# A change to a kernel

A Trainium2 kernel in raw Bass for eight cores. Each change is traced through the code before it is run; then its result is given, and at the end why.

## The inputs

From the reference program:

~~~python
kernel_name = 'mk_metaformer_d1_conv_nhwc512_r4_8652d1'
~~~

The reference program's inputs, by name, type and shape, before any split over the cores:

~~~text
x: float32 [32, 56, 56, 128]
L0_conv_w1: float32 [1, 1, 128, 64]
L0_conv_g1: float32 [64]
L0_conv_b1: float32 [64]
L0_conv_m1: float32 [64]
L0_conv_v1: float32 [64]
L0_conv_w2: float32 [3, 3, 2, 64]
L0_conv_g2: float32 [64]
L0_conv_b2: float32 [64]
L0_conv_m2: float32 [64]
L0_conv_v2: float32 [64]
L0_conv_w3: float32 [1, 1, 64, 128]
L0_conv_g3: float32 [128]
L0_conv_b3: float32 [128]
L0_conv_m3: float32 [128]
L0_conv_v3: float32 [128]
L0_ffn_Wa: float32 [3, 40, 40]
L0_ffn_ba: float32 [3, 40]
L0_ffn_Ws: float32 [3, 40, 40]
L0_ffn_bs: float32 [3, 40]
~~~

## The kernel

This version passes the check below. Parts that the changes do not touch are left out, as marked.

~~~python
from contextlib import ExitStack
import numpy as np
import concourse.bass as bass
from concourse import mybir
F32 = mybir.dt.float32
BF16 = mybir.dt.bfloat16
ALU = mybir.AluOpType
ACT = mybir.ActivationFunctionType
AX_X = mybir.AxisListType.X
P = 128
CORES = 8
BATCH_ALL, HEIGHT, WIDTH, C = 32, 56, 56, 128
BATCH = BATCH_ALL // CORES
CM = 64
HALF = CM // 2
PAIRS = BATCH // 2
NJ, NQ = 7, 8
NPAIR = (NJ + 1) // 2
NK, NO = 4, 2
RING = HEIGHT // (NK * NO)
GROUPS = PAIRS * RING
NT = NJ * P
NH = NT // NO
WPAD = 2
WROW = NJ * NQ * 2
WSLOT = WPAD + WROW
WLEN = RING * NK * WSLOT + 2 * WPAD
WIN_ROWS = (1, 2, 0, 3)
GE = 40
UNITS = 3
U0 = GE + 1
U1 = GE + 2
FW = 32
FB = UNITS * FW
NB = 3
NOUT = 6
H1_COL = (0, 3 * P, 2 * P)
YROWS = 32
YSTEP = 11
NIBBLE = 16
BN_EPS = 0.001
LN1_EPS, LN2_EPS = 1e-6, 1e-5
ROUND = float(2 ** 23)
BIG = float(2 ** 100)
F_NIB, F_HI, F_MID, F_LO, F_ONE, F_OFF = 0, 9, 15, 19, 21, 24
BEHIND = 5
ACT_TILES, ACT_FIRST, FIRST = 3, 2, 5
LAST_FREE = 3
FIRST_TILES = 4
WARM = 8
KEEP_WARM = 5
STEPS = GROUPS + 12
FILLED, FEATURED, DRAINS, LAST_ROWS, LAST_CONV = 6, 9, 14, 17, 19
N_VAR = 1
N_LN = N_VAR + 4
N_RS = 3
N_FEAT = 17
F_READ = 5
N_PICK = 2
N_POST = 8
K_ID, K_W16, K_IOTA, K_EPS, K_NHALF, K_PART = 0, 128, 176, 192, 206, 207
K_END = K_PART + 3
E_BN = K_END
E_W1 = E_BN + 4 * 4
EARLY = E_W1 + CM
L_V2 = 0
L_W3 = L_V2 + 2 * 3 * 2 * HALF
L_L0 = L_W3 + C
L_L1 = L_L0 + 2 * 2 * U0
L_L2 = L_L1 + 2 * UNITS * U1
LATE = L_L2 + (2 * NB - 1) * YROWS
def build(nc, x, early, late, out):
    ctx = ExitStack()
    with ctx:
        def sb(name, shape, dt=F32):
            return ctx.enter_context(nc.sbuf_tensor(name, shape, dt))
        def sem(name):
            return ctx.enter_context(nc.semaphore(name))
        early_sb = sb("early_sb", [P, EARLY])
        late_sb = sb("late_sb", [P, LATE])
        kc = early_sb[:, 0:K_END]
        bn_sb = early_sb[:, E_BN:E_W1].rearrange("p (n s) -> p n s", s=4)
        w1_sb = early_sb[:, E_W1:EARLY]
        v2_sb = late_sb[:, L_V2:L_W3].rearrange("p (h d m) -> p h d m", h=2, d=3)
        w3_raw = late_sb[:, L_W3:L_L0]
        l0_raw = late_sb[0:FB, L_L0:L_L1]
        l1_sb = late_sb[0:UNITS * U0, L_L1:L_L2].rearrange("p (s n) -> p s n", s=2)
        l2_sb = late_sb[0:UNITS * U1, L_L2:LATE].rearrange("p (b n) -> p b n", n=YROWS)
# ... lines 89 to 99 left out
        ident = kc[:, K_ID:K_ID + P]
        first_hit = kc[:, K_W16:K_W16 + 3 * NIBBLE]
        iota1 = kc[:, K_IOTA:K_IOTA + NIBBLE]
        eps = kc[:, K_EPS:K_EPS + 2 * NJ]
        neg_half = kc[:, K_NHALF:K_NHALF + 1]
# ... lines 105 to 123 left out
        flags = sb("flags", [P, NJ, 64], BF16)
        hits = sb("hits", [P, NJ, 3 * NIBBLE], BF16)
        first_bf = sb("first_bf", [P, 3 * NIBBLE], BF16)
        best = sb("best", [P, NJ, 3])
        some = sb("some", [P, NJ, 3])
# ... lines 129 to 133 left out
        yt_sb = sb("yt_sb", [NB * YROWS, P])
        both = sb("both", [P, 2, NJ, 3, 2])
        ysel = sb("ysel", [P, 2, NJ, 3])
        yclip = sb("yclip", [P, 2, NJ, 3])
        active = sb("active", [P, 2, NJ])
        yround = sb("yround", [P, 2, NJ, 2])
        target = sb("target", [P, 2, NJ, 2])
        hot = sb("hot", [P, 2, NJ, 2, NIBBLE])
        pt = ctx.enter_context(nc.psum_tensor("pt", [P, 1024], F32))
        p3 = ctx.enter_context(nc.psum_tensor("p3", [P, 1024], F32))
        p1 = ctx.enter_context(nc.psum_tensor("p1", [P, 512], F32))
        p2 = ctx.enter_context(nc.psum_tensor("p2", [P, 512], F32))
        ph0 = ctx.enter_context(nc.psum_tensor("ph0", [P, 512], F32))
        pm = ctx.enter_context(nc.psum_tensor("pm", [P, 512], F32))
        pyt = p1[0:NB * YROWS, 0:P]
        py = pt[:, NT:NT + NB * YROWS]
# ... lines 150 to 185 left out
        z_act_ready = sem("z_act_ready")
        pick_steps = sem("pick_steps")
        post_steps = [sem(f"post_steps{n}") for n in range(2)]
        BN3_DIAG = 3
        CONV3_SETUP = BN3_DIAG + 1 + 2 * NO
        N_SETUP = CONV3_SETUP + 9 + UNITS + 2
        N_BN = 5
        N_CLEARED = 7
        BN_SCALE1, BN_SCALE2, BN_SCALE3 = 0, 2, 3
        def at(g, count, stage, *part):
            if 0 <= g < count:
                stage(g, *part)
        def act_tiles(g):
            return ACT_FIRST if 1 <= g < FIRST else ACT_TILES
        def feature_rows(g):
            return (p2 if g >= GROUPS - LAST_FREE else ph0)[0:FB, 0:NB * P // 2].bitcast(BF16)
        def layer0_bank(g, c):
            if c == 2 and g == GROUPS - 1:
                return p3[:, 0:512]
            return p3[:, 512:1024] if c == 1 and g >= GROUPS - LAST_FREE else ph0
        def layer1_rows(g, c):
            if g == GROUPS - 1:
                bank, first, n = ((p2, 2 * P, 2 * P), (pm, 2 * P, 2 * P), (ph0, 0, P))[c]
            else:
                bank, first, n = ((p1, 0, 2 * P), (pm, 2 * P, 2 * P), (pm, P, P))[c]
            return bank[0:UNITS * U1, first:first + n]
        with nc.Block() as block:
            @block.sync
            def _(sp):
                def load(g):
                    pair, v = divmod(g, RING)
                    if g >= RING:
                        sp.wait_ge(x1_steps, 2 * (g - RING + 1))
                    if g == 0:
                        sp.dma_start(x_sb[:, v, 0:FIRST_TILES].rearrange("p j c -> p (j c)"), x[g, :, 0:C * FIRST_TILES]).then_inc(x_begun, 16)
                        sp.dma_start(x_sb[:, v, FIRST_TILES:NJ].rearrange("p j c -> p (j c)"), x[g, :, C * FIRST_TILES:NT]).then_inc(x_loaded[v], 16)
                        return
                    if g == 1:
                        sp.wait_ge(x_begun, 16)
                    elif g < 5:
                        sp.wait_ge(x_loaded[g - 2], 16)
                    if g == 4:
                        sp.dma_start(late_sb[:], late).then_inc(late_loaded, 16)
                    sp.dma_start(x_sb[:, v].rearrange("p j c -> p (j c)"), x[g]).then_inc(x_loaded[v], 16)
                def copy_rows(g):
                    pair, v = divmod(g, RING)
                    sp.wait_ge(win_ready, 2 * g + 2)
                    k = NK * v
                    n = NK - 1 if v == RING - 1 else NK
                    sp.dma_start(win[CM:CM + HALF, :, WSLOT * (k + 1):WSLOT * (k + 1 + n)],
                                 win[HALF:CM, :, WSLOT * k:WSLOT * (k + n)]).then_inc(rows_copied[v], 16)
                    n = 1 if v == 0 else 0
                    sp.dma_start(win[CM + HALF:P, :, WSLOT * (k - 1 + n):WSLOT * (k + NK - 1)],
                                 win[0:HALF, :, WSLOT * (k + n):WSLOT * (k + NK)]).then_inc(rows_copied[v], 16)
                def store(g):
                    pair, v = divmod(g, RING)
                    sp.wait_ge(post_steps[g % 2], N_POST * (g // 2 + 1))
                    sp.dma_start(out[g], o_sb[:, v].rearrange("p j c -> p (j c)")).then_inc(out_stored[v], 16)
                for step in range(STEPS):
                    if step < FILLED:
                        at(step, GROUPS, load)
                        at(step - 4, GROUPS, copy_rows)
                    elif step < DRAINS:
                        at(step - 4, GROUPS, copy_rows)
                        at(step, GROUPS, load)
                        at(step - 11, GROUPS, store)
                    else:
                        at(step - 4, GROUPS, copy_rows)
                        at(step - 11, GROUPS, store)
                for v in range(RING):
                    sp.wait_ge(out_stored[v], 16 * PAIRS)
            @block.tensor
            def _(pe):
                def warm_up(_):
                    for n in range(WARM):
                        nc.tensor.matmul(pm[:].rearrange("p (n c) -> p n c", c=P), ones[:], ones[:, None, :].to_broadcast([P, 4, P]),
                                         start=True, stop=True)
                def keep_warm(_):
                    nc.tensor.matmul(pm[:, 0:2 * P].rearrange("p (n c) -> p n c", c=P), ones[:], ones[:, None, :].to_broadcast([P, 2, P]),
                                     start=True, stop=True)
                pe.wait_ge(rings_cleared, 1)
                warm_up(0)
                pe.wait_ge(early_loaded, 16)
                def spread_conv3(_):
                    pe.wait_ge(setup_steps, BN3_DIAG)
                    nc.tensor.matmul(p3[:, 0:2 * C], ones[:], diag[:], start=True, stop=True).then_inc(bn3_psum, 1)
                def transpose(g):
                    v = g % RING
                    pe.wait_ge(z_ready, g + 1)
                    pe.wait_ge(z_act_ready, g + 1)
                    if g >= 1:
                        pe.wait_ge(zt_ready, g)
                    shown = g - 8
                    if shown >= 0:
                        pe.wait_ge(pick_steps, N_PICK * shown + 1)
                    for j in range(NJ):
                        last = nc.tensor.transpose(pt[:, P * j:P * j + P], z_sb[:, v, j], ident)
                    last.then_inc(zt_psum, 1)
                def conv1(g):
# ... lines 285 to 288 left out
                    if g >= 6:
                        pe.wait_ge(h1_ready, 2 * (g - 6) + 1)
                    shown = min(g - 7, GROUPS - 1)
                    if shown >= 0:
                        pe.wait_ge(yt_ready, shown + 1)
# ... lines 294 to 322 left out
                def conv3(g):
                    v = g % RING
                    pe.wait_ge(h2_ready, 2 * (g + 1))
                    if g == 0:
                        pe.wait_ge(setup_steps, CONV3_SETUP)
                    if g >= 1:
                        pe.wait_ge(x1_steps, 2 * g - 1)
                    for j in range(NJ):
                        for o in range(NO):
                            last = nc.tensor.matmul(p3[CM * o:CM * o + CM, P * j:P * j + P], h2_sb[:, j, o], w3_sb[:, o],
                                                    start=True, stop=True)
                    last.then_inc(c3_psum, 1)
# ... lines 335 to 347 left out
                def cols(c):
                    return (0, 2 * P) if c < 2 else (2 * P, P)
# ... lines 350 to 365 left out
                def layer1(g, c):
                    if c == 0 and 1 <= g < GROUPS - 1:
                        pe.wait_ge(yt_ready, g)
                    if c == (2 if g == GROUPS - 1 else 1) and g >= 1:
                        pe.wait_ge(h1_ready, 2 * g)
                    pe.wait_ge(h0_ready, 3 * g + c + 1)
                    lo, n = cols(c)
                    for p in range(2):
                        last = nc.tensor.matmul(layer1_rows(g, c), l1_sb[:, p], h0_sb[:, c, n * p:n * p + n],
                                                start=(p == 0), stop=(p == 1))
                    last.then_inc(h1_psum, 1)
# ... lines 377 to 402 left out
                def outputs(g):
                    v = g % RING
                    pe.wait_ge(yt_ready, g + 1)
                    if g >= 1:
                        pe.wait_ge(pick_steps, N_PICK * (g - 1) + 1)
                    t = min(g + 7, GROUPS - 1)
                    if t >= 0:
                        pe.wait_ge(zt_ready, t + 1)
                    nc.tensor.transpose(py, yt_sb[:], ident[0:NB * YROWS, 0:NB * YROWS]).then_inc(y_psum, 1)
                for step in range(STEPS):
# ... lines 413 to 455 left out
                    elif step == LAST_CONV:
# ... lines 457 to 465 left out
                        at(step - 8, GROUPS, layer1, 1)
                    elif step == LAST_CONV + 1:
                        at(step - 8, GROUPS, layer0, 0)
                        at(step - 8, GROUPS, layer0, 1)
# ... lines 470 to 474 left out
                        at(step - 8, GROUPS, layer1, 1)
                    elif step == LAST_CONV + 2:
                        at(step - 8, GROUPS, features)
                        at(step - 9, GROUPS, layer1, 2)
# ... lines 479 to 485 left out
                        at(step - 8, GROUPS, layer1, 1)
                    elif step == LAST_CONV + 3:
                        layer2_last(0)
                        layer2_last(1)
                        at(step - 9, GROUPS, outputs)
            @block.scalar
            def _(act):
# ... lines 493 to 495 left out
                def zt_out(g):
                    v = g % RING
                    act.wait_ge(zt_psum, g + 1)
                    if g >= RING:
                        act.wait_ge(c1_psum, g - RING + 1)
                    nc.scalar.copy(zt_sb[:, v].rearrange("p j t -> p (j t)"), pt[:, 0:NT]).then_inc(zt_ready, 1)
# ... lines 502 to 515 left out
                def h2_out(g):
                    v = g % RING
                    act.wait_ge(c2_psum, g + 1)
                    if g >= 1:
                        act.wait_ge(c3_psum, g)
                    for o in range(NO):
                        rows = slice(CM * o, CM * o + CM)
                        nc.scalar.activation(h2_sb[rows, :, o].rearrange("p j (a k) -> p j a k", k=NK),
                                             p2[rows, 0:NH].rearrange("p (k j a) -> p j a k", k=NK, j=NJ), ACT.Relu,
                                             scale=bn_scale[rows, BN_SCALE2:BN_SCALE2 + 1],
                                             bias=bn_bias[rows, BN_SCALE2:BN_SCALE2 + 1]).then_inc(h2_ready, 1)
                def normalise_act(g, part):
                    v = g % RING
                    if part == 0:
                        act.wait_ge(rs_steps, N_RS * (g + 1))
                        if g >= RING:
                            act.wait_ge(x1_steps, 2 * (g - RING + 1))
                    for j in range(act_tiles(g) - 1) if part == 0 else range(act_tiles(g) - 1, act_tiles(g)):
                        last = nc.scalar.activation(z_sb[:, v, j], x_sb[:, v, j], ACT.Identity,
                                                    scale=rs_sb[:, v, 0, j:j + 1], bias=rs_sb[:, v, 1, j:j + 1])
                    if part == 1:
                        last.then_inc(z_act_ready, 1)
                def ft_out(g):
                    v = g % RING
                    act.wait_ge(ft_psum, g + 1)
                    if g >= 2:
                        act.wait_ge(h0_psum, 3 * (g - 1))
                    nc.scalar.copy(ft_sb[:, g % 2], feature_rows(g)).then_inc(ft_ready, 1)
                def h0_out(g, c):
                    v = g % RING
                    n = 4 * P if c < 2 else 2 * P
                    act.wait_ge(h0_psum, 3 * g + c + 1)
                    if g >= 1:
                        act.wait_ge(h1_psum, 3 * (g - 1) + c + 1)
                    nc.scalar.activation(h0_sb[:, c, 0:n], layer0_bank(g, c)[0:UNITS * U0, 0:n], ACT.Relu).then_inc(h0_ready, 1)
                def h1_out(g, part):
                    if g == GROUPS - 1:
                        bank, first, lo, n = ((p2, 2 * P, 0, 2 * P), (ph0, 0, 2 * P, P), (pm, 2 * P, 3 * P, 2 * P))[part]
                        act.wait_ge(h1_psum, 3 * g + part + 1)
                    else:
                        bank, first, lo, n = ((p1, 0, 0, 2 * P), (pm, P, 2 * P, 3 * P))[part]
                        act.wait_ge(h1_psum, 3 * g + (1, 3)[part])
                    if g >= 1:
                        act.wait_ge(yt_psum, g)
                    nc.scalar.activation(h1_sb[:, lo:lo + n], bank[0:UNITS * U1, first:first + n], ACT.Relu).then_inc(h1_ready, 1)
                def yt_out(g):
                    v = g % RING
                    act.wait_ge(yt_psum, g + 1)
                    if g >= 1:
                        act.wait_ge(y_psum, g)
                    nc.scalar.copy(yt_sb[:], pyt).then_inc(yt_ready, 1)
                def roots(n):
                    w = n % RING
                    act.wait_ge(ln_steps, N_LN * n + N_VAR)
                    nc.scalar.activation(std[:], veps[:, w], ACT.Sqrt).then_inc(std_ready, 1)
                for step in range(STEPS):
# ... lines 572 to 582 left out
                    elif step < LAST_ROWS:
# ... lines 584 to 598 left out
                        if step < LAST_ROWS - 1:
                            at(step - 8, GROUPS, h1_out, 1)
                    elif step < LAST_CONV:
                        at(step - 8, GROUPS, ft_out)
                        at(step - 5, GROUPS, h2_out)
# ... lines 604 to 609 left out
                        at(step - 8, GROUPS, h0_out, 2)
                    elif step == LAST_CONV:
                        at(step - 8, GROUPS, ft_out)
                        at(step - 9, GROUPS, h1_out, 1)
# ... lines 614 to 618 left out
                        at(step - 7, GROUPS, ft_out)
                    elif step == LAST_CONV + 1:
                        at(step - 2, GROUPS + BEHIND, roots)
                        at(step - 8, GROUPS, h0_out, 0)
# ... lines 623 to 626 left out
                        at(step - 8, GROUPS, h0_out, 2)
                    elif step == LAST_CONV + 2:
                        at(step - 8, GROUPS, ft_out)
                        at(step - 9, GROUPS, h1_out, 1)
# ... lines 631 to 636 left out
                        at(step - 8, GROUPS, h1_out, 2)
                    elif step == LAST_CONV + 3:
                        at(step - 9, GROUPS, yt_out)
            @block.gpsimd
            def _(pool):
                nc.gpsimd.memset(ones[:], 1.0).then_inc(rings_cleared, 1)
                pads = win[:, :, WSLOT:-WSLOT - 2 * WPAD].rearrange("p h (k a) -> p h k a", a=WSLOT)[:, :, :, 0:WPAD]
                nc.gpsimd.memset(pads, 0.0).then_inc(rings_cleared, 1)
                nc.gpsimd.memset(win[:, :, 0:WSLOT], 0.0).then_inc(rings_cleared, 1)
                nc.gpsimd.memset(win[:, :, -WSLOT - 2 * WPAD:], 0.0).then_inc(rings_cleared, 1)
                nc.gpsimd.memset(feat[:], 0.0).then_inc(rings_cleared, 1)
                nc.gpsimd.memset(h2_sb[:], 0.0).then_inc(rings_cleared, 1)
                nc.gpsimd.memset(l0_sb[:], 0.0).then_inc(rings_cleared, 1)
                pool.wait_ge(early_loaded, 16)
                gain, shift, mean, var = (bn_sb[:, n] for n in range(4))
                nc.gpsimd.tensor_scalar(bn_tmp[:], var, 1.0, BN_EPS, ALU.mult, ALU.add).then_inc(bn_folded, 1)
                pool.wait_ge(bn_folded, 1)
                nc.gpsimd.tensor_tensor(bn_bias[:], bn_tmp[:], neg_half.to_broadcast([P, 4]), ALU.pow).then_inc(bn_folded, 1)
                pool.wait_ge(bn_folded, 2)
                nc.gpsimd.tensor_tensor(bn_scale[:], bn_bias[:], gain, ALU.mult).then_inc(bn_folded, 1)
                pool.wait_ge(bn_folded, 3)
                nc.gpsimd.tensor_tensor(bn_tmp[:], bn_scale[:], mean, ALU.mult).then_inc(bn_folded, 1)
                pool.wait_ge(bn_folded, 4)
                nc.gpsimd.tensor_tensor(bn_bias[:], shift, bn_tmp[:], ALU.subtract).then_inc(bn_folded, 1)
                def scales(n):
                    w = n % RING
                    pool.wait_ge(ln_steps, N_LN * (n + 1))
                    nc.gpsimd.tensor_scalar(rs_sb[:, w, 3].rearrange("p (n j) -> p n j", n=2), stats[:, w, :, 0:NJ, 1], -1.0, 1.0,
                                            ALU.mult, ALU.mult).then_inc(rs_steps, 1)
                    nc.gpsimd.tensor_scalar(rs_sb[:, w, 2], rs_sb[:, w, 0], 1.0, 1.0, ALU.mult, ALU.add).then_inc(rs_steps, 1)
                    pool.wait_ge(rs_steps, N_RS * n + 1)
                    nc.gpsimd.tensor_tensor(rs_sb[:, w, 1], rs_sb[:, w, 0], rs_sb[:, w, 3], ALU.mult).then_inc(rs_steps, 1)
                def base_pool(g, part):
                    v = g % RING
                    w = (v + BEHIND) % RING
                    if part == 0:
                        pool.wait_ge(rs_steps, N_RS * (g + BEHIND + 1))
                        pool.wait_ge(feat_steps, N_FEAT * g + F_READ)
                    half = NJ // 2
                    for j in range(half) if part == 0 else range(half, NJ):
                        last = nc.gpsimd.tensor_scalar(o_sb[:, v, j], o_sb[:, v, j], rs_sb[:, w, 2, NJ + j:NJ + j + 1],
                                                       rs_sb[:, w, 1, NJ + j:NJ + j + 1], ALU.mult, ALU.add)
                    if part == 1:
                        last.then_inc(base_ready, 1)
                def normalise(g):
                    v = g % RING
                    pool.wait_ge(rs_steps, N_RS * (g + 1))
                    if g >= RING:
                        pool.wait_ge(x1_steps, 2 * (g - RING + 1))
                    pool.nop(nofuse=True)
                    for j in range(act_tiles(g), NJ):
                        last = nc.gpsimd.tensor_scalar(z_sb[:, v, j], x_sb[:, v, j], rs_sb[:, v, 0, j:j + 1],
                                                       rs_sb[:, v, 1, j:j + 1], ALU.mult, ALU.add)
                    last.then_inc(z_ready, 1)
                for step in range(STEPS):
                    if step < FILLED:
                        at(step, GROUPS + BEHIND, scales)
                        at(step, GROUPS, normalise)
                    elif step < DRAINS:
                        at(step - 8, GROUPS, base_pool, 1)
                        at(step, GROUPS + BEHIND, scales)
                        at(step, GROUPS, normalise)
                        at(step - 7, GROUPS, base_pool, 0)
                    elif step == DRAINS:
                        at(step - 8, GROUPS, base_pool, 1)
                        at(step, GROUPS + BEHIND, scales)
                        at(step - 7, GROUPS, base_pool, 0)
                        at(step - 7, GROUPS, base_pool, 1)
                    else:
                        at(step, GROUPS + BEHIND, scales)
                        if step < DRAINS + 3:
                            for part in range(2):
                                base_pool(2 * step - 22, part)
                            for part in range(2):
                                base_pool(2 * step - 21, part)
                        else:
                            at(step - 5, GROUPS, base_pool, 0)
                            at(step - 5, GROUPS, base_pool, 1)
            @block.vector
            def _(dve):
                nc.vector.memset(warm[:], 1.0).then_inc(warm_ready, 1)
                nc.vector.memset(stats[:], 0.0).then_inc(setup_steps, 1)
                dve.wait_ge(setup_steps, 1)
                def fold_conv3(_):
                    dve.wait_ge(bn_folded, N_BN)
                    nc.vector.tensor_scalar(diag[:, 0:C], ident, bn_scale[:, BN_SCALE3:BN_SCALE3 + 1], None, ALU.mult).then_inc(setup_steps, 1)
                    nc.vector.tensor_scalar(diag[:, C:2 * C], ident, bn_bias[:, BN_SCALE3:BN_SCALE3 + 1], None, ALU.mult).then_inc(setup_steps, 1)
                def split_conv3(_):
                    k = BN3_DIAG
                    dve.wait_ge(late_loaded, 16)
                    dve.wait_ge(rings_cleared, N_CLEARED)
                    dve.wait_ge(bn3_psum, 1)
                    nc.vector.tensor_tensor(w3_sb[:], w3_raw[:, None, :].to_broadcast([P, NO, C]),
                                            p3[:, None, 0:C].to_broadcast([P, NO, C]), ALU.mult).then_inc(setup_steps, 1)
                    dve.wait_ge(setup_steps, k + 1)
                    for o in range(NO):
                        row = CM * (1 - o)
                        nc.vector.tensor_copy(w3_sb[row:row + 1, o], p3[row:row + 1, C:2 * C]).then_inc(setup_steps, 1)
                        nc.vector.memset(h2_sb[row:row + 1, :, o], 1.0).then_inc(setup_steps, 1)
                def split_layer0(_):
                    k = CONV3_SETUP
                    nc.vector.tensor_copy(ident_bf[:], ident).then_inc(setup_steps, 1)
                    nc.vector.tensor_copy(first_bf[:], first_hit).then_inc(setup_steps, 1)
                    dve.wait_ge(rings_cleared, N_CLEARED)
                    ones_cols = feat[:].rearrange("p v (t f) -> p v t f", f=FW)[:, :, 0:NJ, F_ONE:F_ONE + 3]
# ... lines 742 to 747 left out
                    dve.wait_ge(setup_steps, k + 4)
                    nc.vector.tensor_tensor(wide[:], src, part[:, 0], ALU.subtract).then_inc(setup_steps, 1)
                    dve.wait_ge(setup_steps, k + 5)
                    nc.vector.tensor_copy(part[:, 1], wide[:]).then_inc(setup_steps, 1)
                    dve.wait_ge(setup_steps, k + 6)
                    nc.vector.tensor_tensor(part[:, 2], wide[:], part[:, 1], ALU.subtract).then_inc(setup_steps, 1)
                    dve.wait_ge(setup_steps, k + 7)
                    nc.vector.tensor_scalar(wide[:], part[:, 0], pick[0], None, ALU.mult).then_inc(setup_steps, 1)
                    dve.wait_ge(setup_steps, k + 8)
                    nc.vector.scalar_tensor_tensor(wide[:], part[:, 1], pick[1], wide[:], ALU.mult, ALU.add).then_inc(setup_steps, 1)
                    dve.wait_ge(setup_steps, k + 9)
                    to = [(FW * t, l0_sb[FW * t:FW * t + FW, 0:2, :, U0 * t:U0 * t + U0].rearrange("p a s n -> p (a s) n"), 0, 4) for t in range(UNITS)]
                    to += [(0, l0_sb[0:FW, 2, :, U0 * a:U0 * a + U0], 2 * a, 2) for a in range(2)]
                    for row, dst, first, n in to:
                        rows, cols = slice(row, row + FW), slice(U0 * first, U0 * (first + n))
                        nc.vector.scalar_tensor_tensor(dst, part[rows, 2, cols].rearrange("p (s n) -> p s n", n=U0), pick[2][rows],
                                                       wide[rows, cols].rearrange("p (s n) -> p s n", n=U0),
                                                       ALU.mult, ALU.add).then_inc(setup_steps, 1)
                def pair_of(tiles, i):
                    if 2 * i + 1 < NJ:
                        return tiles[:, 2 * i:2 * i + 2].rearrange("p t c -> p c t")
                    return tiles[:, 2 * i, :, None].to_broadcast([P, C, 2])
                def stats1(g, i):
                    pair, v = divmod(g, RING)
                    if g == 0 and i == 0:
                        dve.wait_ge(x_begun, 16)
                    if i == (FIRST_TILES // 2 if g == 0 else 0):
                        dve.wait_ge(x_loaded[v], 16 * (pair + 1))
                    last = nc.vector.bn_stats(stats[:, v, 0, 2 * i:2 * i + 2].rearrange("p t s -> p (t s)"), pair_of(x_sb[:, v], i))
                    if i == NPAIR - 1:
                        last.then_inc(stats1_taken, 1)
                def stats2(g, i):
                    v = g % RING
                    if i == 0:
                        dve.wait_ge(x1_steps, 2 * (g + 1))
                    last = nc.vector.bn_stats(stats[:, (v + BEHIND) % RING, 1, 2 * i:2 * i + 2].rearrange("p t s -> p (t s)"),
                                              pair_of(o_sb[:, v], i))
                    if i == NPAIR - 1:
                        last.then_inc(stats2_taken, 1)
                def moments(n):
                    w = n % RING
                    if n == 0:
                        dve.wait_ge(early_loaded, 16)
                    dve.wait_ge(stats1_taken, min(n, GROUPS - 1) + 1)
                    if n >= BEHIND:
                        dve.wait_ge(stats2_taken, n - BEHIND + 1)
                    if n >= RING:
                        dve.wait_ge(z_ready, n - RING + 1)
                        dve.wait_ge(z_act_ready, n - RING + 1)
                    nc.vector.scalar_tensor_tensor(veps[:, w].rearrange("p (n j) -> p n j", n=2), stats[:, w, :, 0:NJ, 2], 1.0 / C,
                                                   eps.rearrange("p (n j) -> p n j", n=2), ALU.mult, ALU.add).then_inc(ln_steps, 1)
                def inverse(n, part):
                    w = n % RING
# ... lines 801 to 810 left out
                    else:
                        dve.wait_ge(ln_steps, k + 3)
                        old = n - RING - BEHIND
                        if old >= 0:
                            dve.wait_ge(base_ready, old + 1)
                        nc.vector.scalar_tensor_tensor(rs_sb[:, w, 0], near_one[:], 1.5, inv[:], ALU.add, ALU.mult).then_inc(ln_steps, 1)
                def residual(g, part):
                    pair, v = divmod(g, RING)
                    z = z_sb[:, v].rearrange("p j c -> p (j c)")
                    if part == 0:
                        dve.wait_ge(c3_psum, g + 1)
                        nc.vector.tensor_tensor(z, p3[:, 0:NT], z, ALU.add).then_inc(x1_steps, 1)
                    else:
                        dve.wait_ge(x1_steps, 2 * g + 1)
                        if g >= RING:
                            dve.wait_ge(out_stored[v], 16 * pair)
                        nc.vector.scalar_tensor_tensor(o_sb[:, v].rearrange("p j c -> p (j c)"), z, 0.0, x_sb[:, v].rearrange("p j c -> p (j c)"),
                                                       ALU.max, ALU.add).then_inc(x1_steps, 1)
                def features(g, part):
                    v = g % RING
# ... lines 831 to 834 left out
                    def spread(ap, n):
                        return ap[:, :, :, None].to_broadcast([P, NJ, ap.shape[2], n])
                    def each(ap, n):
                        return ap[:, :, None].to_broadcast([P, NJ, n])
                    if part == 0:
                        dve.wait_ge(ln_steps, N_LN * (g + BEHIND + 1))
                        nc.vector.tensor_tensor(tvar[:], veps[:, w, NJ:], rs_sb[:, w, 0, NJ:], ALU.mult).then_inc(feat_steps, 1)
                        nc.vector.scalar_tensor_tensor(cen[:], each(stats[:, w, 1, 0:NJ, 1], 2), -1.0, o_sb[:, v, :, 45:47], ALU.mult, ALU.add).then_inc(feat_steps, 1)
                    elif part == 1:
                        dve.wait_ge(feat_steps, k + 1)
                        nc.vector.scalar_tensor_tensor(thr[:], tvar[:], 0.5, stats[:, w, 1, 0:NJ, 1], ALU.mult, ALU.add).then_inc(feat_steps, 1)
                        dve.wait_ge(feat_steps, k + 2)
                        nc.vector.tensor_tensor(yv[:], cen[:], each(rs_sb[:, w, 0, NJ:], 2), ALU.mult).then_inc(feat_steps, 1)
# ... lines 848 to 855 left out
                    elif part == 3:
                        if g == 0:
                            dve.wait_ge(setup_steps, N_SETUP)
                        dve.wait_ge(feat_steps, k + 5)
                        nc.vector.tensor_tensor(hits[:], flags[:, :, NIBBLE:64], first_bf[:, None, :].to_broadcast([P, NJ, 3 * NIBBLE]),
                                                ALU.mult).then_inc(feat_steps, 1)
                        dve.wait_ge(feat_steps, k + 6)
                        nc.vector.tensor_tensor(rest[:], yv[:], f[:, :, F_HI:F_MID:3], ALU.subtract).then_inc(feat_steps, 1)
                        if g >= RING:
                            dve.wait_ge(pick_steps, N_PICK * (g - RING + 1))
                        nc.vector.tensor_tensor(m[:, :, 0], flags[:, :, 0], flags[:, :, 1], ALU.mult).then_inc(feat_steps, 1)
                    elif part == 4:
                        dve.wait_ge(feat_steps, k + 7)
                        nc.vector.tensor_reduce(best[:], hits[:].rearrange("p t (a n) -> p t a n", n=NIBBLE), AX_X, ALU.min).then_inc(feat_steps, 1)
                        dve.wait_ge(feat_steps, k + 8)
                        nc.vector.tensor_copy(f[:, :, F_MID:F_LO].rearrange("p t (a n) -> p t a n", n=2), spread(rest[:], 2)).then_inc(feat_steps, 1)
                        dve.wait_ge(feat_steps, k + 9)
                        nc.vector.tensor_tensor(notadd[:], flags[:, :, 0], m[:, :, 0], ALU.subtract).then_inc(feat_steps, 1)
                    elif part == 5:
                        dve.wait_ge(feat_steps, k + 10)
                        nc.vector.tensor_scalar(some[:], best[:], 0.0, None, ALU.is_lt).then_inc(feat_steps, 1)
                        dve.wait_ge(feat_steps, k + 11)
                        nc.vector.tensor_tensor(f[:, :, F_LO:F_ONE], rest[:], f[:, :, F_MID:F_LO:2], ALU.subtract).then_inc(feat_steps, 1)
                        dve.wait_ge(feat_steps, k + 12)
                        nc.vector.tensor_tensor(m[:, :, 1], notadd[:], flags[:, :, 2], ALU.mult).then_inc(feat_steps, 1)
                    else:
                        dve.wait_ge(feat_steps, k + 13)
                        nc.vector.scalar_tensor_tensor(f[:, :, F_NIB:F_HI].rearrange("p t (a n) -> p t a n", n=3), spread(best[:], 3), float(NIBBLE),
                                                       spread(some[:], 3), ALU.add, ALU.mult).then_inc(feat_steps, 1)
                        dve.wait_ge(feat_steps, k + 15)
                        nc.vector.tensor_scalar(f[:, :, F_OFF:F_OFF + 2], m, -1.0, 1.0, ALU.mult, ALU.add).then_inc(feat_steps, 1)
                def post(g, part):
                    v = g % RING
                    k = N_POST * (g // 2)
                    done = post_steps[g % 2]
                    m = picks[:, v]
                    chosen, on = both[:, g % 2], active[:, g % 2]
                    if part == 0:
                        dve.wait_ge(y_psum, g + 1)
                        nc.vector.tensor_tensor(chosen, py[:, 0:NJ * YSTEP].rearrange("p (t n) -> p t n", n=YSTEP)[:, :, 0:NOUT].rearrange("p t (a s) -> p t a s", s=2),
                                                      m[:, :, None, :].to_broadcast([P, NJ, 3, 2]), ALU.mult).then_inc(pick_steps, 1)
                        nc.vector.tensor_tensor(on, m[:, :, 0], m[:, :, 1], ALU.add).then_inc(pick_steps, 1)
                    elif part == 1:
                        dve.wait_ge(pick_steps, N_PICK * (g + 1))
                        nc.vector.tensor_tensor(ysel[:, g % 2], chosen[:, :, :, 0], chosen[:, :, :, 1], ALU.add).then_inc(done, 1)
                    elif part == 2:
                        dve.wait_ge(done, k + 1)
                        nc.vector.tensor_scalar(yclip[:, g % 2], ysel[:, g % 2], 0.0, float(NIBBLE - 1), ALU.max, ALU.min).then_inc(done, 1)
                    elif part == 3:
                        dve.wait_ge(done, k + 2)
                        nc.vector.tensor_scalar(yround[:, g % 2], yclip[:, g % 2, :, 0:2], ROUND, ROUND, ALU.add, ALU.subtract).then_inc(done, 1)
                    elif part == 4:
                        dve.wait_ge(done, k + 3)
                        nc.vector.scalar_tensor_tensor(target[:, g % 2], yround[:, g % 2], 1.0, on[:, :, None].to_broadcast([P, NJ, 2]),
                                                             ALU.add, ALU.mult).then_inc(done, 1)
                    elif part == 5:
                        dve.wait_ge(done, k + 4)
                        nc.vector.tensor_tensor(hot[:, g % 2], iota1[:, None, None, :].to_broadcast([P, NJ, 2, NIBBLE]),
                                                      target[:, g % 2, :, :, None].to_broadcast([P, NJ, 2, NIBBLE]), ALU.is_equal).then_inc(done, 1)
                    elif part in (6, 7):
                        n, lo = ((0, 32), (1, 36))[part - 6]
                        dve.wait_ge(done, k + part - 1)
                        if part == 6:
                            dve.wait_ge(base_ready, g + 1)
                        o = o_sb[:, v, :, lo:lo + NIBBLE]
                        nc.vector.scalar_tensor_tensor(o, hot[:, g % 2, :, n], 2.0, o, ALU.mult, ALU.add).then_inc(done, 1)
                    else:
                        dve.wait_ge(done, k + 7)
                        o = o_sb[:, v, :, 40]
                        nc.vector.scalar_tensor_tensor(o, yclip[:, g % 2, :, 2], 0.5, o, ALU.is_gt, ALU.add).then_inc(done, 1)
                for step in range(STEPS):
                    if step < FILLED:
# ... lines 928 to 937 left out
                    elif step < FEATURED:
# ... lines 939 to 975 left out
                        at(step - 8, GROUPS, features, 2)
                    elif step < LAST_CONV + 1:
                        at(step - 9, GROUPS, features, 3)
                        at(step - 3, GROUPS + BEHIND, inverse, 0)
# ... lines 980 to 1005 left out
                        at(step - 8, GROUPS, features, 0)
                        at(step - 8, GROUPS, features, 1)
                        at(step - 8, GROUPS, features, 2)
                    elif step == LAST_CONV + 1:
                        at(step - 9, GROUPS, features, 3)
                        at(step - 3, GROUPS + BEHIND, inverse, 0)
                        at(step - 9, GROUPS, features, 4)
                        at(step - 3, GROUPS + BEHIND, inverse, 1)
                        at(step - 9, GROUPS, features, 5)
                        at(step - 3, GROUPS + BEHIND, inverse, 2)
                        at(step - 9, GROUPS, features, 6)
                        at(step - 3, GROUPS + BEHIND, inverse, 3)
                        at(step - 7, GROUPS, residual, 0)
                        at(step - 11, GROUPS, post, 0)
                        at(step - 8, GROUPS, features, 0)
                        at(step - 8, GROUPS, features, 1)
                        at(step - 8, GROUPS, features, 2)
                        at(step - 8, GROUPS, features, 3)
                        at(step - 8, GROUPS, features, 4)
                        at(step - 8, GROUPS, features, 5)
                        at(step - 8, GROUPS, features, 6)
                        at(step - 7, GROUPS, residual, 1)
                        at(step - 7, GROUPS, stats2, 0)
                        at(step - 7, GROUPS, stats2, 1)
                        at(step - 7, GROUPS, stats2, 2)
                        at(step - 7, GROUPS, stats2, 3)
                        at(step - 2, GROUPS + BEHIND, moments)
                        at(step - 12, GROUPS, post, 5)
                        at(step - 12, GROUPS, post, 6)
                        at(step - 12, GROUPS, post, 7)
                    elif step == LAST_CONV + 2:
                        at(step - 3, GROUPS + BEHIND, inverse, 0)
                        at(step - 13, GROUPS, post, 8)
                        at(step - 3, GROUPS + BEHIND, inverse, 1)
                        at(step - 12, GROUPS, post, 1)
                        at(step - 3, GROUPS + BEHIND, inverse, 2)
                        at(step - 12, GROUPS, post, 2)
                        at(step - 3, GROUPS + BEHIND, inverse, 3)
                        at(step - 11, GROUPS, post, 0)
                        at(step - 8, GROUPS, features, 0)
                        at(step - 8, GROUPS, features, 1)
                        at(step - 8, GROUPS, features, 2)
                        at(step - 8, GROUPS, features, 3)
                        at(step - 8, GROUPS, features, 4)
                        at(step - 8, GROUPS, features, 5)
                        at(step - 8, GROUPS, features, 6)
                        at(step - 12, GROUPS, post, 3)
                        at(step - 11, GROUPS, post, 1)
                        at(step - 12, GROUPS, post, 4)
                        at(step - 11, GROUPS, post, 2)
                        at(step - 12, GROUPS, post, 5)
                        at(step - 11, GROUPS, post, 3)
                        at(step - 12, GROUPS, post, 6)
                        at(step - 11, GROUPS, post, 4)
                        at(step - 12, GROUPS, post, 7)
                        at(step - 11, GROUPS, post, 5)
                        at(step - 12, GROUPS, post, 8)
                        at(step - 11, GROUPS, post, 6)
                    elif step == LAST_CONV + 3:
                        at(step - 12, GROUPS, post, 7)
                        at(step - 11, GROUPS, post, 0)
                        at(step - 12, GROUPS, post, 8)
                        at(step - 11, GROUPS, post, 1)
                        at(step - 11, GROUPS, post, 2)
                        at(step - 11, GROUPS, post, 3)
                        at(step - 11, GROUPS, post, 4)
                        at(step - 11, GROUPS, post, 5)
                        at(step - 11, GROUPS, post, 6)
                        at(step - 11, GROUPS, post, 7)
                        at(step - 11, GROUPS, post, 8)
                    else:
                        at(step - 11, GROUPS, post, 0)
                        at(step - 11, GROUPS, post, 1)
                        at(step - 11, GROUPS, post, 2)
                        at(step - 11, GROUPS, post, 3)
                        at(step - 11, GROUPS, post, 4)
                        at(step - 11, GROUPS, post, 5)
                        at(step - 11, GROUPS, post, 6)
                        at(step - 11, GROUPS, post, 7)
                        at(step - 11, GROUPS, post, 8)
def _constants():
    k = np.zeros((P, K_END), np.float32)
    k[:, K_ID:K_ID + P] = np.eye(P)
    k[:, K_W16:K_W16 + 48] = np.tile(np.arange(-16, 0), 3)
    k[:, K_IOTA:K_IOTA + 16] = np.arange(1, 17)
    k[:, K_EPS:K_EPS + NJ] = LN1_EPS
    k[:, K_EPS + NJ:K_EPS + 2 * NJ] = LN2_EPS
    k[:, K_NHALF] = -0.5
    for row, part in _feature_parts():
        for t in range(UNITS):
            k[FW * t + row, K_PART + part] = 1.0
    return k
def _feature_parts():
    rows = [(F_NIB + 3 * a + n, n) for a in range(3) for n in range(3)]
    rows += [(F_HI + 3 * a + n, n) for a in range(2) for n in range(3)]
    rows += [(F_MID + 2 * a + n, n) for a in range(2) for n in range(2)]
    rows += [(F_LO + a, 0) for a in range(2)]
    rows += [(F_ONE + n, n) for n in range(3)]
    rows += [(F_OFF + a, 0) for a in range(2)]
    return rows
def _layer0(W, b):
    out = np.zeros((2, 2, FW, U0), np.float32)
    for pos in range(2):
        for p in range(2):
# ... lines 1110 to 1121 left out
            o[F_OFF + p, GE] = -1.0
    return out
def _place(inputs):
    f = {n.replace("L0_conv_", "").replace("L0_ffn_", ""): np.asarray(a) for n, a in inputs.items()}
    W, bias = (f["Wa"], f["Ws"]), (f["ba"], f["bs"])
    bn = np.zeros((P, 4, 4), np.float32)
    for n, part in enumerate("gbmv"):
        p1, p2, p3 = f[part + "1"], f[part + "2"], f[part + "3"]
        bn[:, n, 0] = np.tile(p1[:HALF], 4)
        bn[:, n, 1] = np.tile(p1[HALF:], 4)
        bn[:, n, 2] = np.tile(p2, 2)
# ... lines 1133 to 1141 left out
    l0 = np.tile(_layer0(W, bias).transpose(2, 0, 1, 3), (UNITS, 1, 1, 1))
# ... lines 1143 to 1149 left out
        def head(t, m, row, which):
            l2[t, :GE, m, row] = W[p][2][which]
            l2[t, GE + p, m, row] = bias[p][2][which]
# ... lines 1153 to 1166 left out
    for first, part in ((0, _constants()), (E_BN, bn), (E_W1, f["w1"].reshape(C, CM))):
        early[:, first:first + part.size // P] = part.reshape(P, -1)
    w3 = np.tile(f["w3"].reshape(CM, C), (NO, 1))
    for first, rows, part in ((L_V2, P, v2), (L_W3, P, w3), (L_L0, FB, l0), (L_L1, UNITS * U0, l1), (L_L2, UNITS * U1, l2)):
        late[:rows, first:first + part.size // rows] = part.reshape(rows, -1)
    return {"early": early, "late": late}
IMAGE_DIMS = (PAIRS, 2, RING, NK, NO, NJ, NQ, C)
GROUP_ORDER = (0, 2, 4, 6, 1, 3, 5, 7)
def _to_groups(images):
    return np.ascontiguousarray(images.reshape(IMAGE_DIMS).transpose(GROUP_ORDER)).reshape(GROUPS, P, NT)
def _from_groups(groups):
    dims = [IMAGE_DIMS[d] for d in GROUP_ORDER]
    return groups.reshape(dims).transpose(np.argsort(GROUP_ORDER)).reshape(BATCH, HEIGHT, WIDTH, C)
def kernel(**inputs):
    import concourse.bacc as bacc
    from concourse.bass_utils import run_bass_kernel_spmd as run
    nc = bacc.Bacc("TRN2", target_bir_lowering=False, num_devices=CORES)
    weights = {f"{n}_dram": a for n, a in _place({n: a for n, a in inputs.items() if n != "x"}).items()}
    x = np.asarray(inputs["x"]).reshape(CORES, BATCH, HEIGHT, WIDTH, C)
    per_core = [{"x_dram": _to_groups(x[core]), **weights} for core in range(CORES)]
    args = [nc.dram_tensor(n, a.shape, mybir.dt.from_np(a.dtype), kind="ExternalInput").ap() for n, a in per_core[0].items()]
    args.append(nc.dram_tensor("out_dram", (GROUPS, P, NT), F32, kind="ExternalOutput").ap())
    build(nc, *args)
    results = run(nc, per_core, core_ids=list(range(CORES))).results
    return np.concatenate([_from_groups(r["out_dram"]) for r in results], axis=0)
~~~

## The check

Each version is built for the chip and then run in the instruction-level simulator with its race detector on. The run must end, and the outputs must be finite and agree with the reference within bounds. A version can fail by a data race, a semaphore race, a deadlock, NaN or inf, wrong values, a read of memory that it has not written, or a refusal by the build. The simulator fills memory that was never written with NaN and refuses most reads of bytes that still belong to an earlier tile.

## Change 1, to the kernel above

~~~diff
--- before.py
+++ after.py
@@ -58,6 +58,7 @@
 F_READ = 5
 N_PICK = 2
 N_POST = 8
+POOL_POSTS = (6, 7, 8, 9)
 K_ID, K_W16, K_IOTA, K_EPS, K_NHALF, K_PART = 0, 128, 176, 192, 206, 207
 K_END = K_PART + 3
 E_BN = K_END
@@ -688,6 +689,20 @@
                         last = nc.gpsimd.tensor_scalar(z_sb[:, v, j], x_sb[:, v, j], rs_sb[:, v, 0, j:j + 1],
                                                        rs_sb[:, v, 1, j:j + 1], ALU.mult, ALU.add)
                     last.then_inc(z_ready, 1)
+                def post(g):
+                    v = g % RING
+                    k = N_POST * (g // 2)
+                    done = post_steps[g % 2]
+                    chosen, on = both[:, g % 2], active[:, g % 2]
+                    pool.wait_ge(pick_steps, N_PICK * (g + 1))
+                    nc.gpsimd.tensor_tensor(ysel[:, g % 2], chosen[:, :, :, 0], chosen[:, :, :, 1], ALU.add).then_inc(done, 1)
+                    pool.wait_ge(done, k + 1)
+                    nc.gpsimd.tensor_scalar(yclip[:, g % 2], ysel[:, g % 2], 0.0, float(NIBBLE - 1), ALU.max, ALU.min).then_inc(done, 1)
+                    pool.wait_ge(done, k + 2)
+                    nc.gpsimd.tensor_scalar(yround[:, g % 2], yclip[:, g % 2, :, 0:2], ROUND, ROUND, ALU.add, ALU.subtract).then_inc(done, 1)
+                    pool.wait_ge(done, k + 3)
+                    nc.gpsimd.scalar_tensor_tensor(target[:, g % 2], yround[:, g % 2], 1.0, on[:, :, None].to_broadcast([P, NJ, 2]),
+                                                   ALU.add, ALU.mult).then_inc(done, 1)
                 for step in range(STEPS):
                     if step < FILLED:
                         at(step, GROUPS + BEHIND, scales)
@@ -702,16 +717,27 @@
                         at(step, GROUPS + BEHIND, scales)
                         at(step - 7, GROUPS, base_pool, 0)
                         at(step - 7, GROUPS, base_pool, 1)
+                        post(6)
+                    elif step == DRAINS + 1:
+                        at(step, GROUPS + BEHIND, scales)
+                        for part in range(2):
+                            base_pool(8, part)
+                        post(7)
+                        for part in range(2):
+                            base_pool(9, part)
+                    elif step == DRAINS + 2:
+                        at(step, GROUPS + BEHIND, scales)
+                        for part in range(2):
+                            base_pool(10, part)
+                        post(8)
+                        for part in range(2):
+                            base_pool(11, part)
                     else:
                         at(step, GROUPS + BEHIND, scales)
-                        if step < DRAINS + 3:
-                            for part in range(2):
-                                base_pool(2 * step - 22, part)
-                            for part in range(2):
-                                base_pool(2 * step - 21, part)
-                        else:
-                            at(step - 5, GROUPS, base_pool, 0)
-                            at(step - 5, GROUPS, base_pool, 1)
+                        if step == DRAINS + 3:
+                            post(9)
+                        at(step - 5, GROUPS, base_pool, 0)
+                        at(step - 5, GROUPS, base_pool, 1)
             @block.vector
             def _(dve):
                 nc.vector.memset(warm[:], 1.0).then_inc(warm_ready, 1)
@@ -890,8 +916,12 @@
                     done = post_steps[g % 2]
                     m = picks[:, v]
                     chosen, on = both[:, g % 2], active[:, g % 2]
+                    if g in POOL_POSTS and 0 < part < 5:
+                        return
                     if part == 0:
                         dve.wait_ge(y_psum, g + 1)
+                        if g - 2 in POOL_POSTS:
+                            dve.wait_ge(done, k)
                         nc.vector.tensor_tensor(chosen, py[:, 0:NJ * YSTEP].rearrange("p (t n) -> p t n", n=YSTEP)[:, :, 0:NOUT].rearrange("p t (a s) -> p t a s", s=2),
                                                       m[:, :, None, :].to_broadcast([P, NJ, 3, 2]), ALU.mult).then_inc(pick_steps, 1)
                         nc.vector.tensor_tensor(on, m[:, :, 0], m[:, :, 1], ALU.add).then_inc(pick_steps, 1)
@@ -1030,18 +1060,16 @@
                         at(step - 7, GROUPS, stats2, 2)
                         at(step - 7, GROUPS, stats2, 3)
                         at(step - 2, GROUPS + BEHIND, moments)
-                        at(step - 12, GROUPS, post, 5)
-                        at(step - 12, GROUPS, post, 6)
-                        at(step - 12, GROUPS, post, 7)
                     elif step == LAST_CONV + 2:
+                        at(step - 11, GROUPS, post, 0)
+                        at(step - 11, GROUPS, post, 1)
+                        at(step - 11, GROUPS, post, 2)
                         at(step - 3, GROUPS + BEHIND, inverse, 0)
-                        at(step - 13, GROUPS, post, 8)
+                        at(step - 11, GROUPS, post, 3)
                         at(step - 3, GROUPS + BEHIND, inverse, 1)
-                        at(step - 12, GROUPS, post, 1)
+                        at(step - 11, GROUPS, post, 4)
                         at(step - 3, GROUPS + BEHIND, inverse, 2)
-                        at(step - 12, GROUPS, post, 2)
                         at(step - 3, GROUPS + BEHIND, inverse, 3)
-                        at(step - 11, GROUPS, post, 0)
                         at(step - 8, GROUPS, features, 0)
                         at(step - 8, GROUPS, features, 1)
                         at(step - 8, GROUPS, features, 2)
@@ -1049,26 +1077,6 @@
                         at(step - 8, GROUPS, features, 4)
                         at(step - 8, GROUPS, features, 5)
                         at(step - 8, GROUPS, features, 6)
-                        at(step - 12, GROUPS, post, 3)
-                        at(step - 11, GROUPS, post, 1)
-                        at(step - 12, GROUPS, post, 4)
-                        at(step - 11, GROUPS, post, 2)
-                        at(step - 12, GROUPS, post, 5)
-                        at(step - 11, GROUPS, post, 3)
-                        at(step - 12, GROUPS, post, 6)
-                        at(step - 11, GROUPS, post, 4)
-                        at(step - 12, GROUPS, post, 7)
-                        at(step - 11, GROUPS, post, 5)
-                        at(step - 12, GROUPS, post, 8)
-                        at(step - 11, GROUPS, post, 6)
-                    elif step == LAST_CONV + 3:
-                        at(step - 12, GROUPS, post, 7)
-                        at(step - 11, GROUPS, post, 0)
-                        at(step - 12, GROUPS, post, 8)
-                        at(step - 11, GROUPS, post, 1)
-                        at(step - 11, GROUPS, post, 2)
-                        at(step - 11, GROUPS, post, 3)
-                        at(step - 11, GROUPS, post, 4)
                         at(step - 11, GROUPS, post, 5)
                         at(step - 11, GROUPS, post, 6)
                         at(step - 11, GROUPS, post, 7)
~~~

### Trace

1. The hunks, in the diff's order.
 - (a) A new constant `POOL_POSTS = (6, 7, 8, 9)`.
 - (b) A Pool function `post(g)`. It reads `both` and `active`, writes `ysel`, `yclip`, `yround` and `target`, waits on `pick_steps`, and waits on and increments `post_steps[g % 2]`.
 - (c) Pool's schedule: post(6) at step 14, post(7) between base_pool(8) and base_pool(9) at step 15, post(8) between 10 and 11 at step 16, post(9) at step 17.
 - (d) Vector's `post` returns early for parts 1 to 4 of those groups. Part 0 gains `dve.wait_ge(done, k)` when `g - 2` is in the tuple.
 - (e) Vector's step 20 loses `at(step - 12, GROUPS, post, 5)`, 6 and 7.
 - (f) Vector's step 21 gets post parts of `step - 11` and loses every line with `step - 12` and `step - 13`. The `LAST_CONV + 3` header and the first half of its block go, so that block's last lines join step 21 and step 22 falls into `else`.

2. Constants: BATCH = 4, PAIRS = 2, RING = 7, GROUPS = 14, STEPS = 26, DRAINS = 14, LAST_CONV = 19. `N_POST = 8` increments per group go to `post_steps[g % 2]`, one from each of parts 1 to 8. For group g the base is k = 8 * (g // 2): group 6 has 24, group 8 has 32, group 10 has 40 (even semaphore); group 7 has 24, group 9 has 32, group 11 has 40 (odd semaphore).

3. Operands of Pool's `post`. All tensors are SBUF: `both`, `active`, `ysel`, `yclip`, `yround`, `target` come from `sb(...)`. PSUM `py` is read only in part 0, which stays on Vector, so the rule that GpSimd has no PSUM access is kept. The operations are elementwise with the shapes the Vector code used. The Trainium skill does not say whether `scalar_tensor_tensor` is accepted on GpSimd; nothing printed refuses it.

4. Order inside Pool's `post`. The Trainium skill's GPSIMD reference warns that consecutive Pool instructions are no barrier between Q7 cores. Each dependent pair has a wait: `pool.wait_ge(done, k + 1)`, `k + 2`, `k + 3`. The first input pair is covered by `pool.wait_ge(pick_steps, N_PICK * (g + 1))`: for g = 6 that is 14, which both part-0 instructions of group 6 must have reached. Vector's part 5 then has `dve.wait_ge(done, k + 4)`, which needs the four Pool increments. This chain is ordered for groups whose later parts are issued.

5. Does Pool block itself against Vector by waiting early? At step 14 Pool has issued base_pool(6) and base_pool(7) before post(6), which waits for post(6, 0). Vector's part 6 for group 6 needs `base_ready` 7, already covered. Vector's last inverse is n = 18, with `old = 18 - 7 - 5 = 6`, needing `base_ready` 7. The last normalise(13) was at step 13, ahead of post(6). No printed wait on the way to post(6, 0) needs a Pool instruction behind post(6). For post(7), `base_ready` 8 precedes it; for post(8), base_pool(8) to base_pool(10) precede it; for post(9), base_pool(11) does. No cycle appears from that placement.

6. Reuse of the parity buffers. Pool's group 8 instructions write `ysel[:, 0]` only after `pick_steps` 18, which comes from post(8, 0), which now waits `done` >= 32. That covers group 6 completely. For group 6 overwriting group 4's `yclip`, the new guard is absent (4 is not in the tuple), and the placement of post(4, 8) lies in left-out Vector lines. But Pool's write of `yclip` stands behind `pool.wait_ge(done, k + 1)`, 25 for group 6, which needs all 24 increments of groups 0, 2 and 4, post(4, 8) included.

7. Which Vector calls issue parts 5 to 8 of groups 8 and 9? In the passing code step 20 has `at(step - 12, GROUPS, post, 5)`, 6, 7, with 20 - 12 = 8: parts 5 to 7 of group 8. Step 21 has `at(step - 13, GROUPS, post, 8)`, with 21 - 13 = 8: the last part of group 8. Step 21 also has `step - 12` = 9 with parts 1 to 8: all of group 9 after part 0.

8. The same question after the change. Step 20 is left with `at(step - 11, GROUPS, post, 0)`, which is post(9, 0). Step 21 holds only `step - 11` = 10, parts 0 to 8. Step 22 goes to `else` with group 11, step 23 with 12, step 24 with 13. Parts 5 to 8 of group 8 and of group 9 appear in no printed line.

9. Could a left-out line of steps 17 to 19 supply them? The hunk offsets account for every altered line: +1 at line 688, +15 at 702, +26 at 890, +30 at 1030, +28 at 1049. Thus the left-out lines are those of the passing code. Had they already issued part 5, 6, 7 or 8 of group 8, the printed calls would have issued it a second time; parts 6, 7 and 8 add into `o_sb`, so the passing code would have added twice. Group 9's part 0 itself is issued first at step 20, so its later parts cannot lie earlier either. Pool's `post` ends with `target` and never performs `hot` or the additions.

10. The semaphore count on `post_steps[0]`. Groups 0, 2, 4 and 6 give 32. Pool's post(8) gives 4 more, total 36. The next possible incrementer is group 10. At step 21 post(10, 0) runs with k = 8 * 5 = 40 and `g - 2` = 8 in `POOL_POSTS`, hence `dve.wait_ge(done, k)` waits for 40. The only instructions that could raise 36 to 40 are the missing parts of group 8, or group 10's own parts, which stand behind this wait on the same queue. The value stays at 36 and Vector stops.

11. The sync engine meets the same hole: store(8) runs `sp.wait_ge(post_steps[g % 2], N_POST * (g // 2 + 1))` = 40 and stays there too. For group 9, `post_steps[1]` reaches 36 of 40. Consequently `out_stored` for slots 1 and 2 never reaches `16 * PAIRS`.

12. Weighing. The missing parts are certain on every schedule and leave Vector and the sync engine waiting for ever. The legality of the new Pool instruction is unconfirmed. The forecast is a deadlock at Vector's step 21, in post(10, 0), with store(8) blocked on the same semaphore.

Verdict before the run: it deadlocks (chance of passing: 3 in 100).

### Result

The version was refused by the build.

~~~text
ValueError: I-2185: Engine Pool is invalid for TensorScalarPtr instruction. Must be DVE. A scalar_tensor_tensor runs only on the Vector engine (DVE), and the compiler refuses the program. Use nc.vector.scalar_tensor_tensor
  line 1197, in kernel: build(nc, *args)
  line 641, in build: @block.gpsimd
  line 720, in _: post(6)
  line 704, in post: nc.gpsimd.scalar_tensor_tensor(target[:, g % 2], yround[:, g % 2], 1.0, on[:, :, None].to_broadcast([P, NJ, 2]),
~~~

## Trying a fix

The build refuses `nc.gpsimd.scalar_tensor_tensor(target...)`, added by change 1 and reached through `post(6)` at Pool's step 14: Pool may not run that instruction. Line numbers 704 and 720 are those of the failing version. Pool must form (round + 1) * on with legal instructions and still four increments. Subtracting `ROUND - 1.0` makes `yround` round + 1 exactly, so one `tensor_tensor` multiply remains. The refusal hides trace steps 8 to 11: `post_steps[0]` stops at 32 + 4 = 36 while post(10, 0) and store(8) want 40, and group 9 stops likewise. Parts 5 to 8 of group 8 return at step 20, before post(10, 0), and those of group 9 at step 21, before post(11, 0). `pool.wait_ge(done, k)` puts the order of trace step 6 ahead of Pool's first write.

~~~diff
--- before.py
+++ after.py
@@ -695,4 +695,5 @@
                     done = post_steps[g % 2]
                     chosen, on = both[:, g % 2], active[:, g % 2]
+                    pool.wait_ge(done, k)
                     pool.wait_ge(pick_steps, N_PICK * (g + 1))
                     nc.gpsimd.tensor_tensor(ysel[:, g % 2], chosen[:, :, :, 0], chosen[:, :, :, 1], ALU.add).then_inc(done, 1)
@@ -700,8 +701,8 @@
                     nc.gpsimd.tensor_scalar(yclip[:, g % 2], ysel[:, g % 2], 0.0, float(NIBBLE - 1), ALU.max, ALU.min).then_inc(done, 1)
                     pool.wait_ge(done, k + 2)
-                    nc.gpsimd.tensor_scalar(yround[:, g % 2], yclip[:, g % 2, :, 0:2], ROUND, ROUND, ALU.add, ALU.subtract).then_inc(done, 1)
+                    nc.gpsimd.tensor_scalar(yround[:, g % 2], yclip[:, g % 2, :, 0:2], ROUND, ROUND - 1.0, ALU.add, ALU.subtract).then_inc(done, 1)
                     pool.wait_ge(done, k + 3)
-                    nc.gpsimd.scalar_tensor_tensor(target[:, g % 2], yround[:, g % 2], 1.0, on[:, :, None].to_broadcast([P, NJ, 2]),
-                                                   ALU.add, ALU.mult).then_inc(done, 1)
+                    nc.gpsimd.tensor_tensor(target[:, g % 2], yround[:, g % 2], on[:, :, None].to_broadcast([P, NJ, 2]),
+                                            ALU.mult).then_inc(done, 1)
                 for step in range(STEPS):
                     if step < FILLED:
@@ -1061,4 +1062,8 @@
                         at(step - 7, GROUPS, stats2, 3)
                         at(step - 2, GROUPS + BEHIND, moments)
+                        at(step - 12, GROUPS, post, 5)
+                        at(step - 12, GROUPS, post, 6)
+                        at(step - 12, GROUPS, post, 7)
+                        at(step - 12, GROUPS, post, 8)
                     elif step == LAST_CONV + 2:
                         at(step - 11, GROUPS, post, 0)
@@ -1078,4 +1083,8 @@
                         at(step - 8, GROUPS, features, 5)
                         at(step - 8, GROUPS, features, 6)
+                        at(step - 12, GROUPS, post, 5)
+                        at(step - 12, GROUPS, post, 6)
+                        at(step - 12, GROUPS, post, 7)
+                        at(step - 12, GROUPS, post, 8)
                         at(step - 11, GROUPS, post, 5)
                         at(step - 11, GROUPS, post, 6)
~~~

Pool's post now uses only `tensor_scalar` and `tensor_tensor`, instructions this kernel already runs there, though in part with other operations, and 8388607 is exact in fp32. Each group again makes eight increments, so the guards for 40 are met. The added Pool wait needs only earlier parts on Vector. The remaining risk lies in left-out lines: post(6, 8) must precede post(8, 0) on Vector, as is likely, and the placement of groups 6 and 7 must not close a cycle with Pool. Chance of passing: 82 in 100.

The patched version passed the check.

The run confirms that the patched version builds, ends and gives right values in the check; it was not run on a chip. The patch cures the refusal and gives each group its eight increments again. The need for `pool.wait_ge(done, k)` is unproven, and it may add more order than needed. Pool keeps its four parts of groups 6 to 9. The forecast's order of post(6, 8) before post(8, 0) was a guess at left-out lines. For groups 8 and 9 the added Pool wait also counts four increments of Pool's own earlier `post(6)` or `post(7)`, not only parts on Vector; those calls stand earlier on Pool's queue.

## Why change 1 failed

A `scalar_tensor_tensor` runs only on the Vector engine; the rule comes from the message. Before the change every such call in the printed code stood on `nc.vector`, and Pool computed with `memset`, `tensor_scalar` and `tensor_tensor` alone.

The refusal came before any run, so the second fault is read from the code: each group owes its semaphore as many increments as `N_POST` counts, and a part moved to another queue leaves the remaining parts to be issued before the next group of the same parity.

On a chip. The build refuses this version, so no program exists and nothing reaches a chip.

The trace in hindsight. Step 3 left open whether `scalar_tensor_tensor` is accepted on GpSimd and closed with "nothing printed refuses it"; step 12 still called it unconfirmed. The printed kernel gave a hint, not a proof: every `scalar_tensor_tensor` in it is on `nc.vector`, while the compute instructions printed on Pool are `memset`, `tensor_scalar` and `tensor_tensor`. The rule itself is printed only in the message. Step 12 gave this point too little weight, although a refusal by the build precedes any deadlock, so its forecast of a deadlock was wrong.

Steps 7 to 11 name a second fault, the parts 5 to 8 of groups 8 and 9 that are issued nowhere. The count holds in the printed code, but no run showed the deadlock, because the build refused the version first. The patched version issues these parts at steps 20 and 21 and passes.

To carry over. When a compute instruction is moved from the Vector engine to Pool, check that exact instruction's engine support before tracing semaphores: `scalar_tensor_tensor` is refused on Pool, while `tensor_scalar` and `tensor_tensor` with the operations that the patched `post` uses are built there.
